# A change to a kernel

A Trainium2 kernel in Tile for eight cores. Each change is traced through the code before it is run; then its result is given, and at the end why.

## The inputs

From the reference program:

~~~python
kernel_name = 'mk_perceiver_d1_seqx_r8_75bda9'
~~~

The reference program's inputs, by name, type and shape, before any split over the cores:

~~~text
x: bfloat16 [16, 64, 128]
ctx_1024: bfloat16 [16, 1601, 128]
L0_xattn_ln1_g: bfloat16 [128]
L0_xattn_ln1_b: bfloat16 [128]
L0_xattn_ln2_g: bfloat16 [128]
L0_xattn_ln2_b: bfloat16 [128]
L0_xattn_Wq: bfloat16 [128, 1024]
L0_xattn_Wkv: bfloat16 [128, 2048]
L0_xattn_Wo: bfloat16 [1024, 128]
L0_attn_Wq: bfloat16 [256, 128]
L0_attn_Wk: bfloat16 [256, 128]
L0_attn_Wv: bfloat16 [256, 128]
L0_attn_Wo: bfloat16 [128, 256]
L0_attn_lq1: bfloat16 [16, 8]
L0_attn_lk1: bfloat16 [16, 8]
L0_attn_lq2: bfloat16 [16, 8]
L0_attn_lk2: bfloat16 [16, 8]
L0_attn_rms_scale: bfloat16 [16]
L0_ffn_gate_w: bfloat16 [8, 128]
L0_ffn_gate_b: bfloat16 [8]
L0_ffn_expert_w: bfloat16 [8, 128, 128]
L0_ffn_expert_b: bfloat16 [8, 128]
~~~

## The kernel

This version passes the check below. Parts that the changes do not touch are left out, as marked.

~~~python
from concourse import mybir
from concourse.kernels.custom_comms.mesh import tile_mesh_allgather_device
BF = mybir.dt.bfloat16
F32 = mybir.dt.float32
ACT = mybir.ActivationFunctionType
OP = mybir.AluOpType
AX = mybir.AxisListType
CORES = ("core_a", "core_b", "hbm")
D = 128
H = 16
DH = 64
NQ = 64
NKEY = 1601
NT = 13
EPS = 1e-5
def input_shard_spec():
    return {"x": (CORES, None, None), "ctx_1024": (CORES, None, None)}
class Kern:
    def __init__(self, tc, ins, outs, const, work, psum):
        self.tc, self.nc, self.ins, self.outs = tc, tc.nc, ins, outs
        self.const, self.work, self.psum = const, work, psum
    def ps(self, tag, dtype=F32):
        cols = 512 if dtype == F32 else 1024
        bufs = {"s": 3, "m": 2}.get(tag, 1)
        return self.psum.tile([128, cols], dtype, name="ps_" + tag, tag=tag, bufs=bufs)
    def load_first(self):
        nc, c, ins = self.nc, self.const, self.ins
        self.ones_f = c.tile([128, 128], BF, name="ones_f")
        nc.vector.memset(self.ones_f[:], 1.0)
        self.ident = c.tile([128, 128], BF, name="ident")
        nc.gpsimd.affine_select(
            self.ident[:], self.ones_f[:], pattern=[[1, 128]], base=0, channel_multiplier=-1,
            compare_op=OP.is_equal, fill=0.0,
        )
        self.xt = c.tile([128, D], BF, name="xt")
        self.col = c.tile([128, 4], BF, name="col")
        self.wkv = c.tile([128, 2048], BF, name="wkv")
        self.wq = c.tile([128, 1024], BF, name="wq")
        self.cx = [c.tile([128, 12, D], BF, name=f"cx{b}") for b in range(2)]
        self.gb = c.tile([128, 2, D], BF, name="gb")
        self.tl = c.tile([128, D], BF, name="tl")
        self.lo = [c.tile([128, D], BF, name=f"lo{b}") for b in range(2)]
        def colload(eng, i, k):
            eng.dma_start(out=self.col[:, i : i + 1], in_=ins["L0_xattn_" + k][:].unsqueeze(1))
        nc.sync.dma_start(out=self.xt[:], in_=ins["x"][:, :, :].rearrange("b q d -> (b q) d"))
        colload(nc.scalar, 0, "ln2_g")
        colload(nc.scalar, 1, "ln2_b")
        nc.sync.dma_start(out=self.wkv[:, 0:1024], in_=ins["L0_xattn_Wkv"][:, 0:1024])
        nc.sync.dma_start(out=self.wq[:], in_=ins["L0_xattn_Wq"][:, :])
        self.load_ctx(0, 0, 4)
        self.load_ctx(0, 4, 8)
        self.load_ctx(0, 8, 12)
        nc.scalar.preload_act_table_set("natural_log_exp_and_others")
        colload(nc.gpsimd, 2, "ln1_g")
        colload(nc.gpsimd, 3, "ln1_b")
        for i, k in enumerate(("ln1_g", "ln1_b")):
            nc.gpsimd.dma_start(
                out=self.gb[:, i, :],
                in_=ins["L0_xattn_" + k][:].unsqueeze(0).to_broadcast([128, D]),
            )
        self.colf = c.tile([128, 4], F32, name="colf")
        nc.gpsimd.tensor_scalar(self.colf[:, 0:1], self.col[:, 0:1], (1.0 + EPS) ** -0.5, None, OP.mult)
        nc.gpsimd.tensor_copy(self.colf[:, 1:2], self.col[:, 1:2])
        nc.gpsimd.tensor_copy(self.colf[:, 2:4], self.col[:, 2:4])
        ctx = ins["ctx_1024"]
        nc.sync.dma_start(out=self.tl[64:128, :], in_=ctx[0, 1536:1600, :])
        nc.sync.dma_start(out=self.tl[0:64, :], in_=ctx[1, 1536:1600, :])
        for b in range(2):
            nc.gpsimd.memset(self.lo[b][:], 0.0)
        for b in range(2):
            nc.sync.dma_start(
                out=self.lo[b][:].rearrange("(g r) d -> g r d", g=4)[:, 0, :],
                in_=ctx[b, 1600:1601, :].to_broadcast([4, D]),
            )
        for k in range(3):
            self.load_ctx(1, 4 * k, 4 * k + 4)
    def load_ctx(self, b, t0, t1):
        self.nc.sync.dma_start(
            out=self.cx[b][:, t0:t1, :],
            in_=self.ins["ctx_1024"][b, 0:1536, :].rearrange("(p t) d -> p t d", t=12)[:, t0:t1, :],
        )
    def load_rest(self):
        nc, c, ins = self.nc, self.const, self.ins
        nc.sync.dma_start(out=self.wkv[:, 1024:2048], in_=ins["L0_xattn_Wkv"][:, 1024:2048])
        self.wo = c.tile([128, 8, D], BF, name="wo")
        nc.sync.dma_start(out=self.wo[:], in_=ins["L0_xattn_Wo"][:, :].rearrange("(a p) c -> p a c", p=128))
        self.aw = c.tile([128, 3, 2, D], BF, name="aw")
        for i, k in enumerate(("Wq", "Wk", "Wv")):
            nc.sync.dma_start(
                out=self.aw[:, i], in_=ins["L0_attn_" + k][:, :].rearrange("(t p) c -> p t c", p=128)
            )
        self.awo = c.tile([128, 256], BF, name="awo")
        nc.sync.dma_start(out=self.awo[:], in_=ins["L0_attn_Wo"][:, :])
        self.lam = c.tile([128, 4, 128], BF, name="lam")
        for i, k in enumerate(("lq1", "lk1", "lq2", "lk2")):
            nc.sync.dma_start(
                out=self.lam[:, i, :],
                in_=ins["L0_attn_" + k][:, :].rearrange("h d -> (h d)").unsqueeze(0).to_broadcast([128, 128]),
            )
        self.rms = c.tile([128, 16], BF, name="rms")
        nc.sync.dma_start(
            out=self.rms[:], in_=ins["L0_attn_rms_scale"][:].unsqueeze(0).to_broadcast([128, 16])
        )
        self.ew = c.tile([128, 8, D], BF, name="ew")
        nc.sync.dma_start(out=self.ew[:], in_=ins["L0_ffn_expert_w"][:, :, :].rearrange("e d o -> d e o"))
        self.gw = c.tile([8, D], BF, name="gw")
        nc.sync.dma_start(out=self.gw[:], in_=ins["L0_ffn_gate_w"][:, :])
        self.eb = c.tile([8, D], BF, name="eb")
        nc.sync.dma_start(out=self.eb[:], in_=ins["L0_ffn_expert_b"][:, :])
        self.gbb = c.tile([128, 8], BF, name="gbb")
        nc.sync.dma_start(out=self.gbb[:], in_=ins["L0_ffn_gate_b"][:].unsqueeze(0).to_broadcast([128, 8]))
    def consts(self):
        nc, c = self.nc, self.const
        self.eps = c.tile([128, 2], F32, name="eps")
        nc.vector.memset(self.eps[:, 0:1], EPS)
        nc.vector.memset(self.eps[:, 1:2], EPS * EPS / (1.0 + EPS))
        warm = self.ps("a0")
        for i in range(26):
            nc.tensor.matmul(warm[:, 0:128], self.ones_f[:], self.ones_f[:], start=True, stop=True)
    def late_consts(self):
        nc, c = self.nc, self.const
        zer = c.tile([128, 512], BF, name="zer")
        nc.gpsimd.memset(zer[:], 0.0)
        self.neg = c.tile([128, 512], BF, name="neg")
        for b in range(2):
            sl = slice(64 * b, 64 * b + 64)
            nc.gpsimd.affine_select(
                self.neg[sl, :], zer[sl, :], pattern=[[0, 8], [1, 64]], base=0, channel_multiplier=-1,
                compare_op=OP.is_ge, fill=-1e30,
            )
        self.j2 = c.tile([128, 64], BF, name="j2")
        nc.gpsimd.tensor_copy(self.j2[0:64, :], self.ident[0:64, 0:64])
        nc.gpsimd.tensor_copy(self.j2[64:128, :], self.ident[64:128, 64:128])
        self.blk = c.tile([128, 128], BF, name="blk")
        sel1 = c.tile([128, 128], BF, name="sel1")
        sixt = c.tile([128, 128], BF, name="sixt")
# ... lines 137 to 145 left out
        prod = c.tile([128, 2, 128], F32, name="lamprod")
        nc.gpsimd.tensor_tensor(prod[:], self.lam[:, 0:4:2, :], self.lam[:, 1:4:2, :], OP.mult)
        dots = c.tile([128, 32], F32, name="lamdots")
        nc.vector.reduce_sum(dots[:], prod[:].rearrange("p a (h d) -> p (a h) d", d=8), axis=AX.X)
        le = c.tile([128, 32], F32, name="lame")
        nc.scalar.activation(le[:], dots[:], ACT.Exp)
        self.coef = c.tile([128, 16], F32, name="coef")
        nc.vector.memset(self.coef[0:64, :], 1.0)
        nc.vector.scalar_tensor_tensor(
            self.coef[64:128, :], le[64:128, 16:32], -0.8, le[64:128, 0:16], OP.add, OP.subtract
        )
    def head(self):
        nc, c, w = self.nc, self.const, self.work
        self.xl = [c.tile([128, NT, 130], BF, name=f"xl{b}") for b in range(2)]
        self.kT = [c.tile([128, NT, 128], BF, name=f"kT{b}") for b in range(2)]
        self.xlo = [c.tile([128, 4, 130], BF, name=f"xlo{b}") for b in range(2)]
        self.kTlo = [c.tile([128, 32], BF, name=f"kTlo{b}") for b in range(2)]
        self.Q = [c.tile([128, 16, 64], BF, name=f"Q{b}") for b in range(2)]
        self.lT = c.tile([128, 128], BF, name="lT")
        self.wkT = c.tile([128, 8, 128], BF, name="wkT")
        self.qT = [c.tile([128, 8, 64], BF, name=f"qT{b}") for b in range(2)]
        self.lch = {}
        st = w.tile([128, 6], F32, name="stl")
        nc.vector.bn_stats(st[:], self.xt[:])
        mv = w.tile([128, 2], F32, name="mvl")
        nc.vector.bn_aggr(mv[:], st[:])
        rs = w.tile([128, 1], F32, name="rsl")
        self.rstd(rs[:], mv[:, 1:2], 1)
        lh = w.tile([128, D], BF, name="lh")
        nc.vector.tensor_scalar(lh[:], self.xt[:], mv[:, 0:1], rs[:], OP.subtract, OP.mult)
        wf = self.wkT[:].rearrange("p a b -> p (a b)")
        pw = [self.ps("s", BF), self.ps("s", BF)]
        def wk_tr(hp):
            nc.tensor.transpose(
                pw[hp // 4][:, (hp % 4) * 128 : (hp % 4) * 128 + 128], self.wkv[:, hp * 128 : hp * 128 + 128],
                self.ident[:],
            )
        pl = self.ps("m", BF)
        nc.tensor.transpose(pl[:, 0:128], lh[:], self.ident[:])
        for hp in range(4):
# ... lines 186 to 190 left out
        for hp in range(4, 8):
            wk_tr(hp)
        nc.scalar.activation(wf[:, 512:1024], pw[1][:, 0:512], ACT.Copy, scale=0.125)
        pq = [self.ps("a0"), self.ps("a1")]
        for hp in range(8):
            nc.tensor.matmul(
                pq[hp // 4][:, (hp % 4) * 64 : (hp % 4) * 64 + 64], self.wq[:, hp * 128 : hp * 128 + 128],
                self.lT[:, 0:64], start=True, stop=True,
            )
        key = (0, 0)
        self.stats_of(key, self.chunk_src(0, 0))
        self.bn(key, 0)
        self.bn(key, 1)
        qf = self.qT[0][:].rearrange("p a b -> p (a b)")
        nc.vector.tensor_copy(qf[:, 0:256], pq[0][:, 0:256])
        nc.scalar.copy(qf[:, 256:512], pq[1][:, 0:256])
        self.bn(key, 2)
        self.bn(key, 3)
        self.aggr(key)
        ph = [self.ps("a2"), self.ps("s")]
        for hp in range(8):
            for i in range(2):
                self.absorb(ph[i][:, 64 * hp : 64 * hp + 64], 0, i, hp)
        self.rstd_of(key)
        self.norm_of(key, 0, 1)
        nc.scalar.copy(self.Q[0][:, 0:8, :].rearrange("p h q -> p (h q)"), ph[0][:])
        nc.vector.tensor_copy(self.Q[0][:, 8:16, :].rearrange("p h q -> p (h q)"), ph[1][:])
        xh = self.lch[key, "x"]
        p0 = self.ps("m", BF)
        nc.tensor.transpose(p0[:, 0:128], xh[:, 0, :], self.ident[:])
        nc.scalar.activation(
            self.kT[0][:, 0, :], p0[:, 0:128], ACT.Identity, bias=self.colf[:, 3:4], scale=self.colf[:, 2:3]
        )
        pq1 = self.ps("a0")
        for hp in range(8):
            nc.tensor.matmul(
                pq1[:, hp * 64 : hp * 64 + 64], self.wq[:, hp * 128 : hp * 128 + 128],
                self.lT[:, 64:128], start=True, stop=True,
            )
        self.norm_of(key, 1, 4)
        p1 = self.ps("m", BF)
        for i in range(1, 4):
            nc.tensor.transpose(p1[:, i * 128 : i * 128 + 128], xh[:, i, :], self.ident[:])
        self.kcol(self.kT[0][:, 1:4, :].rearrange("p a b -> p (a b)"), p1[:, 128:512])
        self.affine(self.xl[0][:, 0:4, 0:128], xh[:], 4, nc.vector)
        nc.vector.tensor_copy(self.qT[1][:].rearrange("p a b -> p (a b)"), pq1[:])
    def absorb(self, out, b, i, hp):
        sl = slice(64 * i, 64 * i + 64)
        self.nc.tensor.matmul(out, self.wkT[sl, hp, :], self.qT[b][sl, hp, :], start=True, stop=True)
    def queries_b1(self, i):
        pm = self.ps("m")
        for hp in range(8):
            self.absorb(pm[:, 64 * hp : 64 * hp + 64], 1, i, hp)
        self.nc.vector.tensor_copy(
            self.Q[1][:, 8 * i : 8 * i + 8, :].rearrange("p h q -> p (h q)"), pm[:]
        )
    def keys_fill(self):
        nc = self.nc
        for b in range(2):
            nc.gpsimd.memset(self.xl[b][:, :, 128:129], 1.0)
            nc.gpsimd.memset(self.xlo[b][:], 0.0)
            for g in range(4):
                nc.gpsimd.memset(self.xlo[b][32 * g : 32 * g + 1, g, 128:129], 1.0)
    def stats_of(self, key, srcs):
        w = self.work
        mv = w.tile([128, 4, 2], F32, name="mv", bufs=4)
        st = w.tile([128, 4, 6], F32, name="st4", bufs=3)
        rs = w.tile([128, 4], F32, name="rs", bufs=4)
        self.lch[key] = [srcs, mv, rs, st]
        return len(srcs)
    def bn(self, key, i):
        srcs, mv, rs, st = self.lch[key]
        self.nc.vector.bn_stats(st[:, i, :], srcs[i])
    def aggr(self, key):
        srcs, mv, rs, st = self.lch[key]
        n = len(srcs)
        for i in range(n):
            self.nc.vector.bn_aggr(mv[:, i, :], st[:, i, :])
    def rstd_of(self, key):
        srcs, mv, rs, st = self.lch[key]
        self.rstd(rs[:, 0 : len(srcs)], mv[:, 0 : len(srcs), 1])
    def rstd(self, out, var, e=0):
        nc = self.nc
        lnv = self.work.tile([128, 4], F32, name="lnv", bufs=3)
        n = out.shape[-1]
        nc.scalar.activation(lnv[:, 0:n], var, ACT.Ln, bias=self.eps[:, e : e + 1])
        nc.scalar.activation(out, lnv[:, 0:n], ACT.Exp, scale=-0.5)
    def all_stats(self, key, srcs):
        for i in range(self.stats_of(key, srcs)):
            self.bn(key, i)
        self.aggr(key)
    def norm_of(self, key, i0=0, i1=None):
        nc, w = self.nc, self.work
        srcs, mv, rs, st = self.lch[key]
        if i0 == 0:
            self.lch[key, "x"] = w.tile([128, 4, D], BF, name="xh", bufs=4)
        xh = self.lch[key, "x"]
        for i in range(i0, len(srcs) if i1 is None else i1):
            nc.vector.tensor_scalar(xh[:, i, :], srcs[i], mv[:, i, 0:1], rs[:, i : i + 1], OP.subtract, OP.mult)
    def chunk_src(self, b, t0):
        return [self.cx[b][:, t, :] for t in range(t0, t0 + 4)]
    def kcol(self, out, in_):
        self.nc.vector.tensor_scalar(out, in_, self.colf[:, 2:3], self.colf[:, 3:4], OP.mult, OP.add)
    def affine(self, dst, xh, n, eng):
        w = self.work
        xg = w.tile([128, 4, D], BF, name="xg", bufs=3)
        g = self.gb[:, 0, :].unsqueeze(1).to_broadcast([128, n, D])
        bb = self.gb[:, 1, :].unsqueeze(1).to_broadcast([128, n, D])
        eng.tensor_tensor(xg[:, 0:n, :], xh, g, OP.mult)
        eng.tensor_tensor(dst, xg[:, 0:n, :], bb, OP.add)
    def chunk_A(self, b, t0, eng):
        self.affine(self.xl[b][:, t0 : t0 + 4, 0:128], self.lch[(b, t0), "x"][:], 4, eng)
    def chunk_T(self, b, t0):
        xh = self.lch[(b, t0), "x"]
        pt = self.lch[(b, t0), "p"] = self.ps("m", BF)
        for i in range(4):
            self.nc.tensor.transpose(pt[:, i * 128 : i * 128 + 128], xh[:, i, :], self.ident[:])
    def chunk_E(self, b, t0):
        self.kcol(self.kT[b][:, t0 : t0 + 4, :].rearrange("p a b -> p (a b)"), self.lch[(b, t0), "p"][:, 0:512])
    def tail_A(self):
        nc, w = self.nc, self.work
        xh = self.lch["tail", "x"]
        xg = w.tile([128, 4, D], BF, name="xt3")
        self.affine(xg[:, 0:3, :], xh[:, 0:3, :], 3, nc.gpsimd)
        for b in range(2):
            ts = slice(64 - 64 * b, 128 - 64 * b)
            nc.gpsimd.tensor_copy(self.xl[b][ts, 12, 0:128], xg[ts, 0, :])
            for g in range(4):
                nc.gpsimd.tensor_copy(
                    self.xlo[b][32 * g : 32 * g + 1, g, 0:128], xg[32 * g : 32 * g + 1, 1 + b, :]
                )
            ls = slice(64 * b, 64 * b + 64)
            nc.gpsimd.tensor_copy(self.kT[b][:, 12, ls], self.lT[:, ls])
    def tail_T(self):
        nc = self.nc
        xh = self.lch["tail", "x"]
        pt = self.lch["tail", "p"] = self.ps("m", BF)
        for i in range(3):
            nc.tensor.transpose(pt[:, i * 128 : i * 128 + 128], xh[:, i, :], self.ident[:])
        nc.tensor.transpose(pt[:, 384:512], self.lT[:], self.ident[:])
    def tail_E(self):
        nc = self.nc
        pt = self.lch["tail", "p"]
        for b in range(2):
            tc_ = 64 - 64 * b
            ls = slice(64 * b, 64 * b + 64)
            self.kcol(self.kT[b][:, 12, tc_ : tc_ + 64], pt[:, tc_ : tc_ + 64])
            self.kcol(self.kTlo[b][:], pt[:, 128 + 128 * b : 129 + 128 * b].to_broadcast([128, 32]))
            nc.vector.tensor_copy(self.xl[b][ls, 12, 0:128], pt[ls, 384:512])
    def scores(self, b, t, h):
        nc = self.nc
        Qf = self.Q[b][:].rearrange("p h q -> p (h q)")
        ps = self.ps("s")
        if t == "lo":
            for g in range(4):
                nc.tensor.matmul(
                    ps[32 * g : 32 * g + 32, 0:256], self.kTlo[b][:], Qf[:, 256 * g : 256 * g + 256],
                    start=True, stop=True, tile_position=(0, 32 * g),
                )
            p = self.work.tile([128, 256], BF, name="plo", bufs=2)
            nc.scalar.activation(p[:], ps[:, 0:256], ACT.Exp)
            return p
        nc.tensor.matmul(ps[:], self.kT[b][:, t, :], Qf[:, 512 * h : 512 * h + 512], start=True, stop=True)
        p = self.work.tile([128, 512], BF, name="pT", bufs=10)
        nc.scalar.activation(p[:], ps[:], ACT.Exp)
        return p
    def pv(self, b, t, p, h, first, last):
        nc = self.nc
        if first and h == 0:
            self.acc = [self.ps(f"a{k}") for k in range(3)]
        for j in range(4 * h, 4 * h + 4):
            if t == "lo":
                lhsT, rhs = p[0][:, 128 * (j % 2) : 128 * (j % 2) + 128], self.xlo[b][:, j // 2, 0:129]
            else:
                lhsT, rhs = p[h][:, 128 * (j % 4) : 128 * (j % 4) + 128], self.xl[b][:, t, 0:129]
            nc.tensor.matmul(
                self.acc[j // 3][:, (j % 3) * 129 : (j % 3) * 129 + 129], lhsT, rhs,
                start=(first and j % 3 == 0), stop=last, skip_group_check=True,
            )
    def drain_acc(self, b):
        nc, w = self.nc, self.work
        a = self.a = w.tile([128, 8, D], BF, name="aN", bufs=2)
        n = (3, 3, 2)
        v = [self.acc[k][:, 0 : n[k] * 129].rearrange("p (j e) -> p j e", e=129) for k in range(3)]
        r = w.tile([128, 8], F32, name="rA", bufs=2)
        def recip(k):
            nc.vector.reciprocal(r[:, 3 * k : 3 * k + n[k]], v[k][:, :, 128])
        def mul(k):
            nc.vector.tensor_tensor(
                a[:, 3 * k : 3 * k + n[k], :], v[k][:, :, 0:128],
                r[:, 3 * k : 3 * k + n[k]].unsqueeze(2).to_broadcast([128, n[k], 128]), OP.mult,
            )
        if b == 0:
            for k in range(3):
                recip(k)
                mul(k)
        else:
            recip(0)
            recip(1)
            mul(0)
            recip(2)
            mul(2)
            for j in range(3):
                nc.scalar.activation(a[:, 3 + j, :], v[1][:, j, 0:128], ACT.Copy, scale=r[:, 3 + j : 4 + j])
    def out_proj_T(self, b, h):
        nc, w = self.nc, self.work
        if h == 0:
            self.aT = w.tile([128, 1024], BF, name="aT", bufs=2)
        pt = self.ps("m", BF)
        for j in range(4):
            nc.tensor.transpose(pt[:, j * 128 : j * 128 + 128], self.a[:, 4 * h + j, :], self.ident[:])
        dst = self.aT[:, 512 * h : 512 * h + 512]
        if b == 1 and h == 1:
            nc.scalar.copy(dst, pt[:, 0:512])
        else:
            nc.vector.tensor_copy(dst, pt[:, 0:512])
    def out_proj(self, b):
        nc = self.nc
        po = self.ps("m")
        ob = po[64 * b : 64 * b + 64, 0:128]
        for h in range(16):
            nc.tensor.matmul(
                ob, self.aT[:, 64 * h : 64 * h + 64], self.M[:, h, :], start=(h == 0), stop=(h == 15)
            )
        sl = slice(64 * b, 64 * b + 64)
        nc.vector.tensor_tensor(self.x1[sl, :], ob, self.xt[sl, :], OP.add)
    def cross_attention(self):
        nc = self.nc
        steps = [(0, t) for t in range(NT)] + [(0, "lo")]
        steps += [(1, t) for t in range(4)] + [(1, "lo")] + [(1, t) for t in range(4, NT)]
        n0 = 14
        first = {0, n0}
        last = {n0 - 1, len(steps) - 1}
        def S(b, t0):
            return lambda: self.all_stats((b, t0), self.chunk_src(b, t0))
        def N(b, t0, eng=None):
            def f():
                self.norm_of((b, t0))
                if eng is not None:
                    self.chunk_A(b, t0, eng)
            return f
        def T(b, t0):
            return lambda: self.chunk_T(b, t0)
        def E(b, t0):
            return lambda: self.chunk_E(b, t0)
        g = nc.gpsimd
        def R(b, t0):
            return lambda: self.rstd_of((b, t0))
        def tail_S():
            self.all_stats("tail", [self.tl[:], self.lo[0][:], self.lo[1][:]])
        def tail_N():
            self.rstd_of("tail")
            self.norm_of("tail")
            self.tail_A()
        def A(b, t0, eng):
            return lambda: self.chunk_A(b, t0, eng)
        extra = {
            0: [S(0, 4), R(0, 4)],
            1: [N(0, 4), T(0, 4)],
            2: [S(0, 8), E(0, 4), A(0, 4, nc.vector)],
            3: [R(0, 8), tail_S],
            4: [N(0, 8, g)],
            5: [T(0, 8), tail_N],
            6: [E(0, 8), S(1, 0)],
            7: [self.tail_T, R(1, 0)],
            8: [self.tail_E, lambda: self.queries_b1(0)],
            9: [N(1, 0, g), S(1, 4)],
            10: [T(1, 0), R(1, 4), lambda: self.queries_b1(1)],
            11: [E(1, 0), N(1, 4, g)],
            12: [T(1, 4), S(1, 8)],
            13: [E(1, 4), R(1, 8)],
            14: [N(1, 8, g)],
            15: [self.fold_v_T],
            16: [self.fold_v_E],
            17: [T(1, 8), lambda: self.out_proj_T(0, 0)],
            18: [E(1, 8), lambda: self.out_proj_T(0, 1)],
            19: [lambda: self.fold_m(0)],
            20: [lambda: self.fold_m(1)],
            21: [lambda: self.fold_m(2)],
            22: [lambda: self.fold_m(3)],
            23: [self.late_consts, lambda: self.out_proj(0)],
            24: [self.tail_weights_a],
            25: [self.tail_weights_b],
            26: [self.tail_weights_c],
        }
        lag = 2
        P = {}
        for i in range(len(steps) + lag):
            k = i - lag
            for h in range(2):
                if i < len(steps) and not (steps[i][1] == "lo" and h == 1):
                    P.setdefault(i, []).append(self.scores(*steps[i], h))
                if k >= 0:
                    b, t = steps[k]
                    self.pv(b, t, P[k], h, k in first, k in last)
            if k in last:
                self.drain_acc(steps[k][0])
            for f in extra.get(i, ()):
                f()
        self.masks()
        self.out_proj_T(1, 0)
        self.out_proj_T(1, 1)
        self.out_proj(1)
    def fold_v_T(self):
        nc, c, w = self.nc, self.const, self.work
        self.fv = self.ps("m", BF)
        for hp in range(8):
            nc.tensor.transpose(
                self.fv[:, hp * 128 : hp * 128 + 128], self.wkv[:, 1024 + hp * 128 : 1152 + hp * 128], self.ident[:]
            )
        self.wvT = w.tile([128, 8, 128], BF, name="wvT")
        self.M = c.tile([128, 16, D], BF, name="M")
    def fold_v_E(self):
        self.nc.vector.tensor_copy(self.wvT[:].rearrange("p a b -> p (a b)"), self.fv[:])
    def fold_m(self, n):
        nc = self.nc
        i, k = n // 2, n % 2
        sl = slice(64 * i, 64 * i + 64)
        pm = self.ps("m")
        for a in range(4):
            hp = 4 * k + a
            nc.tensor.matmul(
                pm[:, a * 128 : a * 128 + 128], self.wvT[sl, hp, :], self.wo[sl, hp, :], start=True, stop=True
            )
        nc.vector.tensor_copy(
            self.M[:, 8 * i + 4 * k : 8 * i + 4 * k + 4, :].rearrange("p a b -> p (a b)"), pm[:]
        )
    def tail_weights_a(self):
        nc, c, w = self.nc, self.const, self.work
        pt = self.ps("m", BF)
        for i in range(3):
            for t in range(2):
                nc.tensor.transpose(
                    pt[:, (2 * i + t) * 128 : (2 * i + t) * 128 + 128], self.aw[:, i, t, :], self.ident[:]
                )
        self.wqm = c.tile([128, 2, 4, 128], BF, name="wqm")
        nc.gpsimd.memset(self.wqm[:], 0.0)
        src = pt[:, 0:256].rearrange("p (t g m e) -> p t g m e", t=2, g=4, m=4)
        dst = self.wqm[:].rearrange("p t m (g n e) -> p t m g n e", g=4, n=4)
        for t in range(2):
            for m in range(4):
                nc.vector.tensor_copy(dst[:, t, m, :, m, :], src[:, t, :, m, :])
        self.wkvT = c.tile([128, 512], BF, name="wkvT")
        nc.vector.tensor_copy(self.wkvT[:], pt[:, 256:768])
    def tail_weights_b(self):
        nc, c, w = self.nc, self.const, self.work
        wos = w.tile([128, 16, 16], BF, name="wos")
# ... lines 538 to 546 left out
        self.woT = c.tile([128, 264], BF, name="woT")
        nc.vector.tensor_copy(self.woT[:], pw[:, 0:264])
        self.vx = c.tile([128, 16, 17], BF, name="vx")
        nc.gpsimd.memset(self.vx[:, :, 16:17], 1.0)
    def tail_weights_c(self):
# ... lines 552 to 554 left out
        self.gsum = c.tile([128, 8], F32, name="gsum")
        nc.vector.tensor_scalar(self.gsum[:], pg[:, 0:8], -1.0, None, OP.mult)
        self.ewc = c.tile([128, 1024], BF, name="ewc")
        ewf = self.ew[:].rearrange("p e o -> p (e o)")
        for h in range(2):
# ... lines 560 to 564 left out
            )
    def masks(self):
        self.Sb = [self.ps(f"a{k}") for k in range(3)] + [self.ps("s")]
        for g in range(4):
            self.nc.tensor.matmul(
                self.Sb[g][:], self.ident[:], self.neg[:], start=True, stop=False, skip_group_check=True
            )
    def ln_stats(self, src, name):
        nc, w = self.nc, self.work
        st = w.tile([128, 6], F32, name="st" + name)
        nc.vector.bn_stats(st[:], src)
        mv = w.tile([128, 2], F32, name="mv" + name)
        nc.vector.bn_aggr(mv[:], st[:])
        rs = w.tile([128, 1], F32, name="rs" + name)
        self.rstd(rs[:], mv[:, 1:2])
        return mv, rs
    def self_attn(self):
        nc, w = self.nc, self.work
        mv, rs = self.ln_stats(self.x1[:], "a")
        xn = w.tile([128, D], BF, name="xna")
        nc.vector.tensor_scalar(xn[:], self.x1[:], mv[:, 0:1], rs[:], OP.subtract, OP.mult)
        pt = self.ps("m", BF)
        nc.tensor.transpose(pt[:, 0:128], xn[:], self.ident[:])
        XT = w.tile([128, D], BF, name="xTa")
        nc.vector.tensor_copy(XT[:], pt[:, 0:128])
        pk, pq = self.ps("s"), [self.ps("s"), self.ps("m")]
        pv = self.ps("m")
# ... lines 592 to 599 left out
        kT = w.tile([128, 2, 128], BF, name="kTa")
        qT = [w.tile([128, 4, 128], BF, name=f"qTa{t}") for t in range(2)]
# ... lines 602 to 615 left out
        P = w.tile([128, 4, 8, 64], BF, name="Pa")
        sc = 1.0 / (8.0 ** 0.5)
        O = [self.ps("m"), self.ps("m")]
# ... lines 619 to 630 left out
        On = w.tile([128, 2, 16, 16], BF, name="On")
        R = w.tile([128, 2, 16], F32, name="Ra")
# ... lines 633 to 642 left out
        pt = self.ps("s")
        for b in range(2):
            for c2 in range(2):
                nc.tensor.matmul(
                    pt[:, c2 * 128 + b * 64 : c2 * 128 + b * 64 + 64],
                    On[:, b, 8 * c2 : 8 * c2 + 8, :].rearrange("p h e -> p (h e)"), self.j2[:],
                    start=True, stop=True,
                )
        sq = w.tile([128, 256], BF, name="sq")
        nc.scalar.activation(sq[:], pt[:, 0:256], ACT.Square)
        oT = w.tile([128, 256], BF, name="oT")
        nc.vector.tensor_copy(oT[:], pt[:, 0:256])
        pm = self.ps("s")
        nc.tensor.matmul(pm[:, 0:256], self.blk[:], sq[:], start=True, stop=True)
        ln = w.tile([128, 256], F32, name="lnr")
        nc.scalar.activation(ln[:], pm[:, 0:256], ACT.Ln, bias=self.eps[:, 0:1])
        rr = w.tile([128, 256], BF, name="rr")
        nc.scalar.activation(rr[:], ln[:], ACT.Exp, scale=-0.5)
        oN = w.tile([128, 256], BF, name="oN")
        nc.vector.tensor_tensor(oN[:], oT[:], rr[:], OP.mult)
        px = self.ps("m")
        for t in range(2):
            nc.tensor.matmul(
                px[:, 0:128], oN[:, t * 128 : t * 128 + 128], self.woT[:, t * 128 : t * 128 + 128],
                start=(t == 0), stop=(t == 1),
            )
        self.x2b = w.tile([128, D], BF, name="x2b")
        nc.vector.tensor_tensor(self.x2b[:], self.x1[:], px[:, 0:128], OP.add)
        nc.vector.tensor_tensor(self.x2[:], self.x1[:], px[:, 0:128], OP.add)
        self.x2l = w.tile([128, D], BF, name="x2l")
        nc.vector.tensor_tensor(self.x2l[:], self.x2[:], self.x2b[:], OP.subtract)
    def ffn(self):
        nc, w = self.nc, self.work
        pt = [self.ps("m", BF), self.ps("m", BF)]
        xT = [w.tile([128, D], BF, name=f"xTf{i}") for i in range(2)]
        for i, src in enumerate((self.x2b, self.x2l)):
            nc.tensor.transpose(pt[i][:, 0:128], src[:], self.ident[:])
            nc.scalar.copy(xT[i][:], pt[i][:, 0:128])
        mv, rs = self.ln_stats(self.x2[:], "f")
        pg = self.ps("s")
        Y = [self.ps("a0"), self.ps("a1")]
        nc.tensor.matmul(pg[:, 0:8], xT[0][:], self.woT[:, 256:264], start=True, stop=False)
        nc.tensor.matmul(pg[:, 0:8], xT[1][:], self.woT[:, 256:264], start=False, stop=True)
        for h in range(2):
            nc.tensor.matmul(Y[h][:], xT[0][:], self.ewc[:, 512 * h : 512 * h + 512], start=True, stop=True)
        mr = w.tile([128, 1], F32, name="mrf")
        nc.vector.tensor_tensor(mr[:], mv[:, 0:1], rs[:], OP.mult)
        gb = w.tile([128, 8], F32, name="gbf")
        nc.vector.scalar_tensor_tensor(gb[:], self.gsum[:], mr[:], self.gbb[:], OP.mult, OP.add)
        lg = w.tile([128, 8], F32, name="lg")
        nc.vector.scalar_tensor_tensor(lg[:], pg[:, 0:8], rs[:], gb[:], OP.mult, OP.add)
        m8 = w.tile([128, 8], F32, name="m8")
        nc.vector.max(m8[:], lg[:])
        nm = w.tile([128, 1], F32, name="nm")
        nc.vector.tensor_scalar(nm[:], m8[:, 0:1], -1.0, None, OP.mult)
        e = w.tile([128, 8], F32, name="e8")
        nc.scalar.activation(e[:], lg[:], ACT.Exp, bias=nm[:])
        ek = w.tile([128, 8], F32, name="ek")
        sm = w.tile([128, 1], F32, name="sm")
        nc.vector.scalar_tensor_tensor(ek[:], lg[:], m8[:, 1:2], e[:], OP.is_ge, OP.mult, accum_out=sm[:])
        gt = w.tile([128, 8], F32, name="gt")
        nc.vector.tensor_scalar(gt[:], ek[:], rs[:], None, OP.mult)
        ekb = w.tile([128, 8], BF, name="ekb")
        nc.vector.tensor_copy(ekb[:], ek[:])
        Yg = [w.tile([128, 4, D], BF, name=f"Yg{h}") for h in range(2)]
        nc.vector.tensor_tensor(
            Yg[0][:], Y[0][:].rearrange("p (e o) -> p e o", e=4),
            gt[:, 0:4].unsqueeze(2).to_broadcast([128, 4, D]), OP.mult,
        )
        for i in range(4):
            nc.scalar.activation(Yg[1][:, i, :], Y[1][:, i * 128 : i * 128 + 128], ACT.Copy, scale=gt[:, 4 + i : 5 + i])
        pe = self.ps("m", BF)
        nc.tensor.transpose(pe[0:8, 0:128], ekb[:], self.ident[:])
        ekT = w.tile([8, 128], BF, name="ekT")
        nc.vector.tensor_copy(ekT[:], pe[0:8, 0:128])
        rg = w.tile([128, 1], F32, name="rg")
        nc.vector.reciprocal(rg[:], sm[:])
        acc = self.ps("a2")
        for n, (h, i) in enumerate([(1, 0), (1, 1), (0, 0), (0, 1), (0, 2), (0, 3), (1, 2), (1, 3)]):
            nc.tensor.matmul(acc[:, 0:128], self.ident[:], Yg[h][:, i, :], start=(n == 0), stop=False)
        nc.tensor.matmul(acc[:, 0:128], ekT[:], self.eb[:], start=False, stop=True)
        yo = w.tile([128, D], BF, name="yo")
        nc.vector.scalar_tensor_tensor(yo[:], acc[:, 0:128], rg[:], self.x2[:], OP.mult, OP.add)
        return yo
def kernel(tc, ins, outs):
    nc = tc.nc
# ... lines 729 to 732 left out
    ):
        k = Kern(tc, ins, outs, const, work, psum)
        k.x1 = const.tile([128, D], F32, name="x1")
        k.x2 = const.tile([128, D], F32, name="x2")
        ET = mybir.EngineType
        with tc.manual_schedule(engines={ET.PE, ET.Activation, ET.DVE, ET.Pool, ET.SP}):
            k.load_first()
            k.consts()
            k.head()
            k.keys_fill()
            k.load_rest()
            k.cross_attention()
            k.self_attn()
            y = k.ffn()
        every = const.tile([128, 8, D], BF, name="every")
# ... lines 748 to 752 left out
~~~

## The check

Each version is built for the chip and then run in the instruction-level simulator with its race detector on. The run must end, and the outputs must be finite and agree with the reference within bounds. A version can fail by a data race, a semaphore race, a deadlock, NaN or inf, wrong values, a read of memory that it has not written, or a refusal by the build. The simulator fills memory that was never written with NaN and refuses most reads of bytes that still belong to an earlier tile. Tile gives a tile its slot at its first write; tiles of one tag take their slots in the order in which the code first writes them, while other ready work may be reordered; a deadlock over slots is found when the kernel is built. The race detector takes semaphore waits and drains, with what follows from them, as order. Queue order serves between TensorE's matmuls and transposes, except in the row-tile case below; on another engine it does not order a compute instruction's write after an earlier compute instruction's read, whatever the distance. It also counts as data races, when nothing orders them, two engines on one PSUM bank and 32-partition quadrant, reads included; two matmuls from different row tiles of one tiling mode into one bank and quadrant; and two Pool instructions in which different Q7 cores both read or both write the same 16 partitions, the cores being counted from each operand's start partition. A wait on an engine's compute instruction covers its earlier compute instructions. Most reads of SBUF or PSUM bytes last written under another tensor's name are refused, padding included.

## Change 1, to the kernel above

~~~diff
--- before.py
+++ after.py
@@ -114,6 +114,8 @@
         self.eps = c.tile([128, 2], F32, name="eps")
         nc.vector.memset(self.eps[:, 0:1], EPS)
         nc.vector.memset(self.eps[:, 1:2], EPS * EPS / (1.0 + EPS))
+        self.mhalf = c.tile([128, 4], F32, name="mhalf")
+        nc.vector.memset(self.mhalf[:], -0.5)
         warm = self.ps("a0")
         for i in range(26):
             nc.tensor.matmul(warm[:, 0:128], self.ones_f[:], self.ones_f[:], start=True, stop=True)
@@ -158,13 +160,14 @@
         nc, c, w = self.nc, self.const, self.work
         self.xl = [c.tile([128, NT, 130], BF, name=f"xl{b}") for b in range(2)]
         self.kT = [c.tile([128, NT, 128], BF, name=f"kT{b}") for b in range(2)]
-        self.xlo = [c.tile([128, 4, 130], BF, name=f"xlo{b}") for b in range(2)]
+        self.xlo = [c.tile([128, 130], BF, name=f"xlo{b}") for b in range(2)]
         self.kTlo = [c.tile([128, 32], BF, name=f"kTlo{b}") for b in range(2)]
         self.Q = [c.tile([128, 16, 64], BF, name=f"Q{b}") for b in range(2)]
         self.lT = c.tile([128, 128], BF, name="lT")
         self.wkT = c.tile([128, 8, 128], BF, name="wkT")
         self.qT = [c.tile([128, 8, 64], BF, name=f"qT{b}") for b in range(2)]
         self.lch = {}
+        self.aT = c.tile([128, 16, 2, 64], BF, name="aT")
         st = w.tile([128, 6], F32, name="stl")
         nc.vector.bn_stats(st[:], self.xt[:])
         mv = w.tile([128, 2], F32, name="mvl")
@@ -201,17 +204,22 @@
         self.stats_of(key, self.chunk_src(0, 0))
         self.bn(key, 0)
         self.bn(key, 1)
+        self.aggr(key, 0, 2)
+        self.rstd_pool(key, 0, 2)
         qf = self.qT[0][:].rearrange("p a b -> p (a b)")
         nc.vector.tensor_copy(qf[:, 0:256], pq[0][:, 0:256])
         nc.scalar.copy(qf[:, 256:512], pq[1][:, 0:256])
         self.bn(key, 2)
         self.bn(key, 3)
-        self.aggr(key)
+        self.aggr(key, 2, 4)
+        self.rstd_pool(key, 2, 4)
         ph = [self.ps("a2"), self.ps("s")]
         for hp in range(8):
             for i in range(2):
                 self.absorb(ph[i][:, 64 * hp : 64 * hp + 64], 0, i, hp)
-        self.rstd_of(key)
+        warm = self.ps("s")
+        for i in range(12):
+            nc.tensor.matmul(warm[:, 0:128], self.ident[:], self.ones_f[:], start=True, stop=True)
         self.norm_of(key, 0, 1)
         nc.scalar.copy(self.Q[0][:, 0:8, :].rearrange("p h q -> p (h q)"), ph[0][:])
         nc.vector.tensor_copy(self.Q[0][:, 8:16, :].rearrange("p h q -> p (h q)"), ph[1][:])
@@ -221,10 +229,10 @@
         nc.scalar.activation(
             self.kT[0][:, 0, :], p0[:, 0:128], ACT.Identity, bias=self.colf[:, 3:4], scale=self.colf[:, 2:3]
         )
-        pq1 = self.ps("a0")
+        self.pq1 = self.ps("a0")
         for hp in range(8):
             nc.tensor.matmul(
-                pq1[:, hp * 64 : hp * 64 + 64], self.wq[:, hp * 128 : hp * 128 + 128],
+                self.pq1[:, hp * 64 : hp * 64 + 64], self.wq[:, hp * 128 : hp * 128 + 128],
                 self.lT[:, 64:128], start=True, stop=True,
             )
         self.norm_of(key, 1, 4)
@@ -232,25 +240,27 @@
         for i in range(1, 4):
             nc.tensor.transpose(p1[:, i * 128 : i * 128 + 128], xh[:, i, :], self.ident[:])
         self.kcol(self.kT[0][:, 1:4, :].rearrange("p a b -> p (a b)"), p1[:, 128:512])
-        self.affine(self.xl[0][:, 0:4, 0:128], xh[:], 4, nc.vector)
-        nc.vector.tensor_copy(self.qT[1][:].rearrange("p a b -> p (a b)"), pq1[:])
+        nc.vector.tensor_copy(self.qT[1][:].rearrange("p a b -> p (a b)"), self.pq1[:])
+        self.keys_fill()
+        self.affine(self.xl[0][:, 0:2, 0:128], xh[:, 0:2, :], 2, nc.gpsimd)
+        self.affine(self.xl[0][:, 2:4, 0:128], xh[:, 2:4, :], 2, nc.gpsimd)
     def absorb(self, out, b, i, hp):
         sl = slice(64 * i, 64 * i + 64)
         self.nc.tensor.matmul(out, self.wkT[sl, hp, :], self.qT[b][sl, hp, :], start=True, stop=True)
-    def queries_b1(self, i):
-        pm = self.ps("m")
+    def queries_b1(self):
+        pm = [self.ps("m"), self.ps("m")]
         for hp in range(8):
-            self.absorb(pm[:, 64 * hp : 64 * hp + 64], 1, i, hp)
-        self.nc.vector.tensor_copy(
-            self.Q[1][:, 8 * i : 8 * i + 8, :].rearrange("p h q -> p (h q)"), pm[:]
-        )
+            for i in range(2):
+                self.absorb(pm[i][:, 64 * hp : 64 * hp + 64], 1, i, hp)
+        for i in range(2):
+            self.nc.vector.tensor_copy(
+                self.Q[1][:, 8 * i : 8 * i + 8, :].rearrange("p h q -> p (h q)"), pm[i][:]
+            )
     def keys_fill(self):
         nc = self.nc
         for b in range(2):
             nc.gpsimd.memset(self.xl[b][:, :, 128:129], 1.0)
-            nc.gpsimd.memset(self.xlo[b][:], 0.0)
-            for g in range(4):
-                nc.gpsimd.memset(self.xlo[b][32 * g : 32 * g + 1, g, 128:129], 1.0)
+            nc.gpsimd.memset(self.xlo[b][:, 128:129], 1.0)
     def stats_of(self, key, srcs):
         w = self.work
         mv = w.tile([128, 4, 2], F32, name="mv", bufs=4)
@@ -261,11 +271,15 @@
     def bn(self, key, i):
         srcs, mv, rs, st = self.lch[key]
         self.nc.vector.bn_stats(st[:, i, :], srcs[i])
-    def aggr(self, key):
+    def aggr(self, key, i0=0, i1=None):
         srcs, mv, rs, st = self.lch[key]
-        n = len(srcs)
-        for i in range(n):
+        for i in range(i0, len(srcs) if i1 is None else i1):
             self.nc.vector.bn_aggr(mv[:, i, :], st[:, i, :])
+    def rstd_pool(self, key, i0, i1):
+        srcs, mv, rs, st = self.lch[key]
+        ve = self.work.tile([128, 4], F32, name="ve", bufs=2)
+        self.nc.gpsimd.tensor_scalar(ve[:, i0:i1], mv[:, i0:i1, 1], EPS, None, OP.add)
+        self.nc.gpsimd.tensor_tensor(rs[:, i0:i1], ve[:, i0:i1], self.mhalf[:, i0:i1], OP.pow)
     def rstd_of(self, key):
         srcs, mv, rs, st = self.lch[key]
         self.rstd(rs[:, 0 : len(srcs)], mv[:, 0 : len(srcs), 1])
@@ -311,15 +325,14 @@
         nc, w = self.nc, self.work
         xh = self.lch["tail", "x"]
         xg = w.tile([128, 4, D], BF, name="xt3")
-        self.affine(xg[:, 0:3, :], xh[:, 0:3, :], 3, nc.gpsimd)
+        nc.gpsimd.tensor_tensor(
+            xg[:, 0:3, :], xh[:, 0:3, :], self.gb[:, 0, :].unsqueeze(1).to_broadcast([128, 3, D]), OP.mult
+        )
         for b in range(2):
             ts = slice(64 - 64 * b, 128 - 64 * b)
-            nc.gpsimd.tensor_copy(self.xl[b][ts, 12, 0:128], xg[ts, 0, :])
-            for g in range(4):
-                nc.gpsimd.tensor_copy(
-                    self.xlo[b][32 * g : 32 * g + 1, g, 0:128], xg[32 * g : 32 * g + 1, 1 + b, :]
-                )
             ls = slice(64 * b, 64 * b + 64)
+            nc.gpsimd.tensor_tensor(self.xl[b][ts, 12, 0:128], xg[ts, 0, :], self.gb[ts, 1, :], OP.add)
+            nc.gpsimd.tensor_tensor(self.xlo[b][:, 0:128], xg[:, 1 + b, :], self.gb[:, 1, :], OP.add)
             nc.gpsimd.tensor_copy(self.kT[b][:, 12, ls], self.lT[:, ls])
     def tail_T(self):
         nc = self.nc
@@ -358,13 +371,21 @@
         nc = self.nc
         if first and h == 0:
             self.acc = [self.ps(f"a{k}") for k in range(3)]
+        if t == "lo":
+            if h == 0:
+                for j in (0, 4, 6, 1, 5, 7, 2, 3):
+                    g = j // 2
+                    nc.tensor.matmul(
+                        self.acc[j // 3][:, (j % 3) * 129 : (j % 3) * 129 + 129],
+                        p[0][32 * g : 32 * g + 1, 128 * (j % 2) : 128 * (j % 2) + 128],
+                        self.xlo[b][32 * g : 32 * g + 1, 0:129],
+                        start=False, stop=last, skip_group_check=True, tile_position=(32 * g, 0),
+                    )
+            return
         for j in range(4 * h, 4 * h + 4):
-            if t == "lo":
-                lhsT, rhs = p[0][:, 128 * (j % 2) : 128 * (j % 2) + 128], self.xlo[b][:, j // 2, 0:129]
-            else:
-                lhsT, rhs = p[h][:, 128 * (j % 4) : 128 * (j % 4) + 128], self.xl[b][:, t, 0:129]
             nc.tensor.matmul(
-                self.acc[j // 3][:, (j % 3) * 129 : (j % 3) * 129 + 129], lhsT, rhs,
+                self.acc[j // 3][:, (j % 3) * 129 : (j % 3) * 129 + 129],
+                p[h][:, 128 * (j % 4) : 128 * (j % 4) + 128], self.xl[b][:, t, 0:129],
                 start=(first and j % 3 == 0), stop=last, skip_group_check=True,
             )
     def drain_acc(self, b):
@@ -393,30 +414,28 @@
             for j in range(3):
                 nc.scalar.activation(a[:, 3 + j, :], v[1][:, j, 0:128], ACT.Copy, scale=r[:, 3 + j : 4 + j])
     def out_proj_T(self, b, h):
-        nc, w = self.nc, self.work
-        if h == 0:
-            self.aT = w.tile([128, 1024], BF, name="aT", bufs=2)
+        nc = self.nc
         pt = self.ps("m", BF)
         for j in range(4):
             nc.tensor.transpose(pt[:, j * 128 : j * 128 + 128], self.a[:, 4 * h + j, :], self.ident[:])
-        dst = self.aT[:, 512 * h : 512 * h + 512]
+        dst = self.aT[:, 8 * h : 8 * h + 8, b, :]
+        src = pt[:, 0:512].rearrange("p (h q) -> p h q", h=8)
         if b == 1 and h == 1:
-            nc.scalar.copy(dst, pt[:, 0:512])
+            nc.scalar.copy(dst, src)
         else:
-            nc.vector.tensor_copy(dst, pt[:, 0:512])
-    def out_proj(self, b):
+            nc.vector.tensor_copy(dst, src)
+    def out_proj(self):
         nc = self.nc
         po = self.ps("m")
-        ob = po[64 * b : 64 * b + 64, 0:128]
         for h in range(16):
             nc.tensor.matmul(
-                ob, self.aT[:, 64 * h : 64 * h + 64], self.M[:, h, :], start=(h == 0), stop=(h == 15)
-            )
-        sl = slice(64 * b, 64 * b + 64)
-        nc.vector.tensor_tensor(self.x1[sl, :], ob, self.xt[sl, :], OP.add)
+                po[:, 0:128], self.aT[:, h].rearrange("p b q -> p (b q)"), self.M[:, h, :],
+                start=(h == 0), stop=(h == 15),
+            )
+        nc.vector.tensor_tensor(self.x1[:], po[:, 0:128], self.xt[:], OP.add)
     def cross_attention(self):
         nc = self.nc
-        steps = [(0, t) for t in range(NT)] + [(0, "lo")]
+        steps = [(0, t) for t in range(NT - 1)] + [(0, "lo"), (0, NT - 1)]
         steps += [(1, t) for t in range(4)] + [(1, "lo")] + [(1, t) for t in range(4, NT)]
         n0 = 14
         first = {0, n0}
@@ -445,17 +464,17 @@
         def A(b, t0, eng):
             return lambda: self.chunk_A(b, t0, eng)
         extra = {
-            0: [S(0, 4), R(0, 4)],
-            1: [N(0, 4), T(0, 4)],
-            2: [S(0, 8), E(0, 4), A(0, 4, nc.vector)],
+            0: [S(0, 4)],
+            1: [R(0, 4), N(0, 4, g)],
+            2: [T(0, 4), S(0, 8), E(0, 4)],
             3: [R(0, 8), tail_S],
             4: [N(0, 8, g)],
             5: [T(0, 8), tail_N],
             6: [E(0, 8), S(1, 0)],
             7: [self.tail_T, R(1, 0)],
-            8: [self.tail_E, lambda: self.queries_b1(0)],
-            9: [N(1, 0, g), S(1, 4)],
-            10: [T(1, 0), R(1, 4), lambda: self.queries_b1(1)],
+            8: [self.tail_E, N(1, 0, g)],
+            9: [self.queries_b1, S(1, 4)],
+            10: [T(1, 0), R(1, 4)],
             11: [E(1, 0), N(1, 4, g)],
             12: [T(1, 4), S(1, 8)],
             13: [E(1, 4), R(1, 8)],
@@ -465,13 +484,11 @@
             17: [T(1, 8), lambda: self.out_proj_T(0, 0)],
             18: [E(1, 8), lambda: self.out_proj_T(0, 1)],
             19: [lambda: self.fold_m(0)],
-            20: [lambda: self.fold_m(1)],
-            21: [lambda: self.fold_m(2)],
-            22: [lambda: self.fold_m(3)],
-            23: [self.late_consts, lambda: self.out_proj(0)],
-            24: [self.tail_weights_a],
-            25: [self.tail_weights_b],
-            26: [self.tail_weights_c],
+            21: [lambda: self.fold_m(1)],
+            22: [self.late_consts],
+            23: [self.tail_weights_a],
+            24: [self.tail_weights_b],
+            25: [self.tail_weights_c],
         }
         lag = 2
         P = {}
@@ -487,10 +504,10 @@
                 self.drain_acc(steps[k][0])
             for f in extra.get(i, ()):
                 f()
-        self.masks()
         self.out_proj_T(1, 0)
         self.out_proj_T(1, 1)
-        self.out_proj(1)
+        self.out_proj()
+        self.masks()
     def fold_v_T(self):
         nc, c, w = self.nc, self.const, self.work
         self.fv = self.ps("m", BF)
@@ -502,19 +519,21 @@
         self.M = c.tile([128, 16, D], BF, name="M")
     def fold_v_E(self):
         self.nc.vector.tensor_copy(self.wvT[:].rearrange("p a b -> p (a b)"), self.fv[:])
-    def fold_m(self, n):
-        nc = self.nc
-        i, k = n // 2, n % 2
-        sl = slice(64 * i, 64 * i + 64)
-        pm = self.ps("m")
+    def fold_m(self, k):
+        nc = self.nc
+        pm = [self.ps("m"), self.ps("m")]
         for a in range(4):
             hp = 4 * k + a
-            nc.tensor.matmul(
-                pm[:, a * 128 : a * 128 + 128], self.wvT[sl, hp, :], self.wo[sl, hp, :], start=True, stop=True
-            )
-        nc.vector.tensor_copy(
-            self.M[:, 8 * i + 4 * k : 8 * i + 4 * k + 4, :].rearrange("p a b -> p (a b)"), pm[:]
-        )
+            for i in range(2):
+                sl = slice(64 * i, 64 * i + 64)
+                nc.tensor.matmul(
+                    pm[i][:, a * 128 : a * 128 + 128], self.wvT[sl, hp, :], self.wo[sl, hp, :],
+                    start=True, stop=True,
+                )
+        for i in range(2):
+            nc.vector.tensor_copy(
+                self.M[:, 8 * i + 4 * k : 8 * i + 4 * k + 4, :].rearrange("p a b -> p (a b)"), pm[i][:]
+            )
     def tail_weights_a(self):
         nc, c, w = self.nc, self.const, self.work
         pt = self.ps("m", BF)
@@ -650,8 +669,6 @@
                 )
         sq = w.tile([128, 256], BF, name="sq")
         nc.scalar.activation(sq[:], pt[:, 0:256], ACT.Square)
-        oT = w.tile([128, 256], BF, name="oT")
-        nc.vector.tensor_copy(oT[:], pt[:, 0:256])
         pm = self.ps("s")
         nc.tensor.matmul(pm[:, 0:256], self.blk[:], sq[:], start=True, stop=True)
         ln = w.tile([128, 256], F32, name="lnr")
@@ -659,7 +676,7 @@
         rr = w.tile([128, 256], BF, name="rr")
         nc.scalar.activation(rr[:], ln[:], ACT.Exp, scale=-0.5)
         oN = w.tile([128, 256], BF, name="oN")
-        nc.vector.tensor_tensor(oN[:], oT[:], rr[:], OP.mult)
+        nc.vector.tensor_tensor(oN[:], pt[:, 0:256], rr[:], OP.mult)
         px = self.ps("m")
         for t in range(2):
             nc.tensor.matmul(
@@ -680,11 +697,13 @@
             nc.scalar.copy(xT[i][:], pt[i][:, 0:128])
         mv, rs = self.ln_stats(self.x2[:], "f")
         pg = self.ps("s")
-        Y = [self.ps("a0"), self.ps("a1")]
+        Y = [self.ps("a0"), self.ps("a1"), self.ps("a2")]
+        ne = (3, 3, 2)
         nc.tensor.matmul(pg[:, 0:8], xT[0][:], self.woT[:, 256:264], start=True, stop=False)
         nc.tensor.matmul(pg[:, 0:8], xT[1][:], self.woT[:, 256:264], start=False, stop=True)
-        for h in range(2):
-            nc.tensor.matmul(Y[h][:], xT[0][:], self.ewc[:, 512 * h : 512 * h + 512], start=True, stop=True)
+        for h in range(3):
+            n = ne[h] * 128
+            nc.tensor.matmul(Y[h][:, 0:n], xT[0][:], self.ewc[:, 384 * h : 384 * h + n], start=True, stop=True)
         mr = w.tile([128, 1], F32, name="mrf")
         nc.vector.tensor_tensor(mr[:], mv[:, 0:1], rs[:], OP.mult)
         gb = w.tile([128, 8], F32, name="gbf")
@@ -704,21 +723,25 @@
         nc.vector.tensor_scalar(gt[:], ek[:], rs[:], None, OP.mult)
         ekb = w.tile([128, 8], BF, name="ekb")
         nc.vector.tensor_copy(ekb[:], ek[:])
-        Yg = [w.tile([128, 4, D], BF, name=f"Yg{h}") for h in range(2)]
-        nc.vector.tensor_tensor(
-            Yg[0][:], Y[0][:].rearrange("p (e o) -> p e o", e=4),
-            gt[:, 0:4].unsqueeze(2).to_broadcast([128, 4, D]), OP.mult,
-        )
-        for i in range(4):
-            nc.scalar.activation(Yg[1][:, i, :], Y[1][:, i * 128 : i * 128 + 128], ACT.Copy, scale=gt[:, 4 + i : 5 + i])
+        Yg = [w.tile([128, 3, D], BF, name=f"Yg{h}") for h in range(3)]
+        for h in (0, 2):
+            n = ne[h]
+            nc.vector.tensor_tensor(
+                Yg[h][:, 0:n, :], Y[h][:, 0 : n * 128].rearrange("p (e o) -> p e o", e=n),
+                gt[:, 3 * h : 3 * h + n].unsqueeze(2).to_broadcast([128, n, D]), OP.mult,
+            )
+        for i in range(3):
+            nc.scalar.activation(
+                Yg[1][:, i, :], Y[1][:, i * 128 : i * 128 + 128], ACT.Copy, scale=gt[:, 3 + i : 4 + i]
+            )
         pe = self.ps("m", BF)
         nc.tensor.transpose(pe[0:8, 0:128], ekb[:], self.ident[:])
         ekT = w.tile([8, 128], BF, name="ekT")
         nc.vector.tensor_copy(ekT[:], pe[0:8, 0:128])
         rg = w.tile([128, 1], F32, name="rg")
         nc.vector.reciprocal(rg[:], sm[:])
-        acc = self.ps("a2")
-        for n, (h, i) in enumerate([(1, 0), (1, 1), (0, 0), (0, 1), (0, 2), (0, 3), (1, 2), (1, 3)]):
+        acc = self.ps("s")
+        for n, (h, i) in enumerate([(1, 0), (0, 0), (0, 1), (0, 2), (1, 1), (1, 2), (2, 0), (2, 1)]):
             nc.tensor.matmul(acc[:, 0:128], self.ident[:], Yg[h][:, i, :], start=(n == 0), stop=False)
         nc.tensor.matmul(acc[:, 0:128], ekT[:], self.eb[:], start=False, stop=True)
         yo = w.tile([128, D], BF, name="yo")
@@ -739,7 +762,6 @@
             k.load_first()
             k.consts()
             k.head()
-            k.keys_fill()
             k.load_rest()
             k.cross_attention()
             k.self_attn()
~~~

### Trace

1. Hunks in order.
 - `consts`: new `mhalf` [128,4] F32.
 - `head`: `xlo` shrinks to [128,130]; `aT` becomes a constant [128,16,2,64]; chunk (0,0) takes its rstd on Pool; 12 warm matmuls on tag `s`; `pq1` becomes an attribute; `keys_fill` moves in; the affine goes to Pool in halves.
 - `queries_b1`: two `m` tiles, with i interleaved.
 - `keys_fill`: only column 128 of `xlo`.
 - `aggr` takes a range; `rstd_pool` is new.
 - `tail_A`: adds write directly to `xl` and `xlo`.
 - `pv`: the `lo` step uses K=1 row-tiled matmuls.
 - `out_proj_T`/`out_proj`: both batches in one group.
 - Schedule: `lo` of batch 0 moves before tile 12; `extra` is rearranged; `masks` goes last.
 - `fold_m`: two `m` tiles.
 - `self_attn`: `oT` dropped.
 - `ffn`: Y in three banks a0 to a2; `acc` on `s`.

2. `mhalf` and `rstd_pool`. Are all bytes written before they are read? `nc.vector.memset(self.mhalf[:], -0.5)` covers four columns. For (0,2), `aggr(key, 0, 2)` writes mv 0:2, Pool writes ve 0:2, and `OP.pow` gives rs 0:2; (2,4) uses a second `ve` slot, columns 2:4 only. Operands are SBUF tiles, legal in memory for Pool. The Trainium skill does not say whether Pool takes pow, so a small build doubt remains.

3. Head slots. Tag `s` has three slots: pw[0], pw[1], ph[1], then warm, which takes pw[0]'s. The first `wf` half that evacuates pw[0] is probably in the left-out lines of `head`; a slot is only handed over after its accessors in any case. ph[1] is evacuated after warm, but warm does not need ph[1]'s slot, so there is no cycle. `pq1` takes a0 after pq[0] is copied to `qf`, and `acc` takes a0 after the `qT[1]` copy.

4. `affine(self.xl[0][:, 0:2, 0:128], xh[:, 0:2, :], 2, nc.gpsimd)`: n=2 matches both sides, the second half covers tiles 2:4, and `keys_fill` writes a disjoint column 128. The reads at pv for t=0..3 take columns 0:129, all written.

5. `xlo`. Who writes row 32g, columns 0:129? Column 128 comes from the memset and 0:128 from `tail_A` over all partitions; 129 is never read. The source rows of `lo` are zero except rows 32g; zero variance plus EPS gives a finite rstd. `tail_N` runs at i=5 and the first `lo` pv at i=14. No NaN arises.

6. The `lo` arithmetic. Scores write the same key 32 times into each quadrant g, for Q columns 256g to 256g+255. Head pair j then reads row 32g with g=j//2, columns 128·(j%2). j=5 gives g=2, columns 128:256, which is Q columns 640:768, pair 5. `start=False` is sound because `lo` is index 12 of batch 0 and index 4 of batch 1, never first. P[k] has one entry and h=1 returns early. The values agree.

7. The `lo` placement in PSUM. Each matmul carries `tile_position=(32 * g, 0)` and writes `self.acc[j // 3]` over 128 output partitions, all four quadrants. By hand, in issue order:
 - j=0: row tile 0, bank a0
 - j=4: row tile 64, bank a1
 - j=6: row tile 96, bank a2
 - j=1: row tile 0, bank a0
 - j=5: row tile 64, bank a1
 - j=7: row tile 96, bank a2
 - j=2: row tile 32, bank a0
 - j=3: row tile 32, bank a1

 Bank a2 sees only row tile 96. Bank a0 sees row tile 0 twice and then row tile 32. Bank a1 sees row tile 64 twice and then row tile 32.

8. Does anything order j=1 before j=2? Two matmuls, j=5 and j=7, lie between, both in the same tiling mode on other row tiles. The operands of j=2 are `p[0]` and `xlo[b]`, both already waited for by j=0, so no new wait comes from ACT or Pool. No engine reads `acc[0]` in between. Both are TensorE writes into one PSUM tile, and Tile gives such a pair queue order only. The check says queue order does not serve across row tiles. Distance is neither a wait nor a drain.

9. Would disjoint columns save it? j=1 uses columns 129:258 and j=2 uses 258:387. The Trainium skill's PSUM page states that different row tiles cannot access one bank at the same time and that software must synchronise them; it measured a collision for two row tiles of one mode in one bank and quadrant. Columns therefore do not separate the pair. The same holds for j=5 (row tile 64) and j=3 (row tile 32) in a1. The full-height matmuls around the step are of another mode and do not stand between these pairs.

10. Other row-tiled places. `absorb` in `queries_b1` alternates sl=0:64 and 64:128, but i selects `pm[i]`, two live tiles and so two banks. `fold_m` does likewise with `pm[i]`. A later tile reusing one of these slots waits for the DVE copy, which follows the matmuls.

11. `aT` and `out_proj`. `aT[:, 8h:8h+8, b, :]` receives 8 heads of 64 queries; four (b,h) calls fill it. The lhsT of 128 columns orders b then q, matching `x1` rows. M is filled by `fold_m(0)` and `fold_m(1)` at i=19 and 21: k=0,1 and i=0,1 give all 16 heads.

12. `self_attn`: `oN` reads `pt` on DVE while `sq` read it on ACT. `rr` depends on `sq` through the blk matmul, so the two reads are ordered. `ffn`: 384+384+256=1024 columns of `ewc`, and expert slices 0:3, 3:6, 6:8 match `gt`; `acc` adds all eight experts. `masks` last takes a0 to a2 after `drain_acc(1)`, with no slot cycle visible.

13. Weighing. The pairs j=1/j=2 in a0 and j=5/j=3 in a1 are unordered row tiles writing one bank and quadrant, on every schedule that keeps the TensorE order, and they occur in both batches. The pow operand is only a doubt that no printed line decides. The forecast is a data race, met first at the batch 0 `lo` step.

Verdict before the run: it fails with a data race (chance of passing: 10 in 100).

### Result

The version failed with a data race.

~~~text
concourse.bass_interp.WorkerRaceCondition: Worker process crashed during simulation: 1 (exit code 1), 2 (exit code 1), 3 (exit code 1), 4 (exit code 1), 5 (exit code 1), 6 (exit code 1), 7 (exit code 1), 8 (exit code 1)
Worker 1 raised bass_rust.PsumBankConflict: PSUM bank conflict (core 0): PE WRITE(ps_a0_380) and the earlier PE WRITE(ps_a0_380) both use PSUM bank 0, partitions 0-31, and nothing orders them: the earlier instruction is PE instruction #500 and engine PE is only synchronized with PE instructions through #446. PSUM collision: two Tensor Engine matmuls from different row tiles (stationary operands at SBUF partitions 0 and 32, tiling mode 32x128) write the same PSUM bank quadrant (partitions 0-127 and 0-127) without ordering. The PE array runs different row tiles of one tiling mode concurrently; o [cut]
Prior Instruction I-736 :  PE Matmult out=[dt.float32@ps_a0_380_set+129:[[512, 128], [1, 129]]] in=[dt.bfloat16@xlo0_183_set:[[130, 1], [1, 129]], dt.bfloat16@plo_683_set+128:[[256, 1], [1, 128]]] start_tensor_calc=False stop_tensor_calc=False tile_size=(32, 128) tile_position=(0, 0) ldweights=False  layer=timed_kernel
Current Instruction I-739 :  PE Matmult out=[dt.float32@ps_a0_380_set+258:[[512, 128], [1, 129]]] in=[dt.bfloat16@xlo0_183_set+4160:[[130, 1], [1, 129]], dt.bfloat16@plo_683_set+8192:[[256, 1], [1, 128]]] start_tensor_calc=False stop_tensor_calc=False tile_size=(32, 128) tile_position=(32, 0) ldweights=False  layer=timed_kernel
Prior Instruction Traceback:
File "kernel.py", line 766, in kernel
k.cross_attention()
File "kernel.py", line 502, in cross_attention
self.pv(b, t, P[k], h, k in first, k in last)
File "kernel.py", line 378, in pv
nc.tensor.matmul(
Current Instruction Traceback:
File 
~~~

## Trying a fix

Steps 7 to 9 found it: PE instruction #500 (I-736, j=1, row tile 0, offset 129) and I-739 (j=2, row tile 32, offset 258) write `ps_a0_380`, with PE synchronized only through #446. Step 7's j=5/j=3 pair repeats it in a1; each bank needs one row tile.

~~~diff
--- before.py
+++ after.py
@@ -356,11 +356,12 @@
         ps = self.ps("s")
         if t == "lo":
-            for g in range(4):
+            for g in range(3):
+                q0 = min(384 * g, 640)
                 nc.tensor.matmul(
-                    ps[32 * g : 32 * g + 32, 0:256], self.kTlo[b][:], Qf[:, 256 * g : 256 * g + 256],
+                    ps[32 * g : 32 * g + 32, 0:384], self.kTlo[b][:], Qf[:, q0 : q0 + 384],
                     start=True, stop=True, tile_position=(0, 32 * g),
                 )
-            p = self.work.tile([128, 256], BF, name="plo", bufs=2)
-            nc.scalar.activation(p[:], ps[:, 0:256], ACT.Exp)
+            p = self.work.tile([128, 384], BF, name="plo", bufs=2)
+            nc.scalar.activation(p[0:96, :], ps[0:96, 0:384], ACT.Exp)
             return p
         nc.tensor.matmul(ps[:], self.kT[b][:, t, :], Qf[:, 512 * h : 512 * h + 512], start=True, stop=True)
@@ -374,9 +375,10 @@
         if t == "lo":
             if h == 0:
-                for j in (0, 4, 6, 1, 5, 7, 2, 3):
-                    g = j // 2
+                for j in (0, 3, 6, 1, 4, 7, 2, 5):
+                    g = j // 3
+                    q = 128 * j - min(384 * g, 640)
                     nc.tensor.matmul(
                         self.acc[j // 3][:, (j % 3) * 129 : (j % 3) * 129 + 129],
-                        p[0][32 * g : 32 * g + 1, 128 * (j % 2) : 128 * (j % 2) + 128],
+                        p[0][32 * g : 32 * g + 1, q : q + 128],
                         self.xlo[b][32 * g : 32 * g + 1, 0:129],
                         start=False, stop=last, skip_group_check=True, tile_position=(32 * g, 0),
~~~

With g = j // 3 the row tile follows the bank: a0 takes row tile 0, a1 takes 32, a2 takes 64. Quadrant 2 starts at Q column 640, so j=6 and j=7 sit at 128 and 256, and all 96 by 384 scores read are written. `plo` grows by 512 bytes per partition over its two buffers. Batch 1 and later stages have not yet been seen in the run, so a hidden second fault remains the main risk. Chance of passing: 86 in 100.

The patched version passed the check.

The run confirms that the build, the simulator and its race detector accept both `lo` steps and all later stages; the patched version was not run on a chip. The patch cures the fault and adds no wait: a0, a1 and a2 each take one row tile. That is the patch's choice, not a need as the try puts it: a wait or a drain between the row tiles of a bank would also order them. It gives up the fourth row tile, 96, and scores Q columns 640:768 twice, in quadrants 1 and 2. Row 96 of `xlo` is now filled but never read by `pv`.

## Why change 1 failed

The deciding rule stands in the message, in the check and on the Trainium skill's PSUM page: different row tiles of one tiling mode run concurrently, so queue order does not serve between them in one bank and quadrant. The kernel before the change had no such pair, because its `lo` matmuls used all 128 rows with zeros in `xlo`. A chip could be harmed too: the page reports a measured collision error at four or more fp32 columns per matmul, and these write 129.

The trace in hindsight. The forecast was right. Steps 7 and 8 decided it: the list of banks and row tiles, and the absence of any wait between j=1 and j=2. Both hold. Steps 8, 9 and 13 name only the nearest pairs; by step 7's list, j=0 with j=2, and j=4 with j=3, are further ones. Step 3 rested on left-out lines of `head` with "probably". The open doubt over `OP.pow` on Pool in steps 2 and 13 is settled as to the build and the simulator, which accept it in the patched version; a chip was not run. The a1 pairs were not reported before the run ended; by the same rule they would race as well, and `g = j // 3` in the patched version removes them too.

To carry over. When a change splits small-K matmuls over row tiles, tabulate row tile against PSUM bank and quadrant for each index: any bank and quadrant written from two row tiles of one mode needs a wait or a drain between them, since distance in the TensorE queue is neither.
